# A change to a kernel

A Trainium2 kernel in raw Bass. Each change is traced through the code before it is run; then its result is given, and at the end why.

## The inputs

The reference program's inputs, by name, type and shape:

~~~text
x: float32 [100000, 64]
src: int32 [25000]
dst: int32 [25000]
edge_attr_3: float32 [25000, 3]
edge_weight: float32 [25000]
L0_gnn_w_proj: float32 [4, 64, 64]
L0_gnn_radial_score: float32 [4, 64]
L0_gnn_tangential_score: float32 [4, 64]
L0_gnn_radial_distance_scale: float32 []
L0_gnn_w_out: float32 [64, 64]
L1_gnn_nb_W: float32 [3, 64, 64]
L1_gnn_nb_b: float32 [3, 64]
L1_gnn_self_W: float32 [3, 64, 64]
L1_gnn_self_b: float32 [3, 64]
L1_gnn_att1_W: float32 [3, 128, 64]
L1_gnn_att1_b: float32 [3, 64]
L1_gnn_att2_W: float32 [3, 64, 1]
L1_gnn_att2_b: float32 [3, 1]
~~~

## The kernel

This version passes the check below. Parts that the changes do not touch are left out, as marked.

~~~python
from contextlib import ExitStack
import numpy as np
import concourse.bass as bass
from concourse import mybir
F32 = mybir.dt.float32
BF16 = mybir.dt.bfloat16
I32 = mybir.dt.int32
ALU = mybir.AluOpType
ACT = mybir.ActivationFunctionType
AX = mybir.AxisListType
ds = bass.ds
P = 128
N, F = 100000, 64
E = 25000
HEADS, LAYERS = 4, 3
H8 = 2 * HEADS
GAMMA, ZETA = -0.45, 1.05
LN_EPS = 1e-5
TE = 126
T = 200
HT = T // 2
SLOTS = T * TE
C = 4
# ... lines 24 to 33 stand in the diff
HALF = N // 2
COLS = 98
OFFSET = 1 << 23
FLIP = -2147483648 + 32767
NOWHERE = 2.0e6
FAR = 1.0e6
T1 = 196
# ... lines 41 to 48 left out
HUGE = 3.4028234663852886e38
HC = 16
KC = 13
TS16 = HC * KC
SCAN = KC * TE
RW = 8
DCH = 96
DEPTH = 6
# ... lines 57 to 63 stand in the diff
TAILP = (N - P * RW * DCH) // (2 * RW)
assert P * RW * DCH + 2 * RW * TAILP == N
def build(nc, a, out):
    ctx = ExitStack()
    with ctx:
        def sb(name, shape, dt=F32):
            return ctx.enter_context(nc.sbuf_tensor(name, shape, dt))
# ... lines 71 to 77 left out
        rowe_d = dram("row_of_edge", (1, T * P), BF16)
        dstf_d = dram("dst_float", (SORT, 1))
        run_d = dram("run_flags", (1, TS16 * TE + 1), BF16)
        same0_d = dram("same_as_before0", (1, T * 128 + 128), BF16)
# ... lines 82 to 90 left out
        big = sb("big", [P, T, ROWF])
        big1, big2, LG = big[:, :, 0:F], big[:, :, F + H8:ROWF], big[:, :, F:F + H8]
        regs = sb("regs", [P, T * F])
        den = sb("den", [P, 9 * RW * F + 192])
        flat_big = big[:, :, :].rearrange("p t f -> p (t f)")
        b1, b2 = flat_big[:, 0:T * F], flat_big[:, T * F:2 * T * F]
        dX, dC, dQ = [[den[:, k * 512:(k + 1) * 512].rearrange("p (r f) -> p r f", f=F) for k in ks]
                      for ks in (range(DEPTH), (DEPTH, DEPTH), range(DEPTH + 1, DEPTH + 3))]
        dstat = sb("dstat", [P, 2, 3, RW])
        KA, KB = b1[:, 0:512], b1[:, 512:1024]
        NI = b1[:, 1024:1536].bitcast(I32)
# ... lines 102 to 120 left out
        NXr = b2[0:RB1, 2000:2258]
        EX, EXr = b2[0:RB1, 2300:2556], b2[0:RB1, 2600:2856]
        NP, EP = b2[0:RB1, 2900:3158], b2[0:RB1, 3200:3456]
        SC, SN = b2[0:RB1, 3500:3756], b2[0:RB1, 3800:4056]
        FULL = b2[0:RB1, 4060:4061]
        N48 = b2[0:RB1, 4061:4062]
        SMB = b2[0:RB1, 4100:4228].bitcast(BF16)
        PIX = [b2[0:RB1, 4300 + k * RB1:4300 + (k + 1) * RB1] for k in range(2)]
        PADZ = b1[0:3, 9700:9700 + PADS // 6].bitcast(BF16)
        HM = b2[0:RB1, 8996:8998]
        T2 = b2[0:RB1, 9000:9256]
        EQ = [b2[0:RB1, 9300 + k * 256:9556 + k * 256] for k in range(2)]
        STEPM = b2[0:RB1, 9820:9820 + RB1]
        scat_i = [sb(f"scat_i{o}", [P, n_], I32) for o, n_ in enumerate((T, T1))]
# ... lines 135 to 138 left out
        stepn = b2[:, 1700:1956].bitcast(I32)
# ... lines 140 to 146 left out
        own0, far0 = [Gf[:, k * T:(k + 1) * T].bitcast(I32) for k in range(2)]
        wz = Gf[:, 2 * T:4 * T].rearrange("p (t r) -> p t r", r=2)
        col_e = Gf[:, 4 * T:5 * T]
        w_e = b2[:, 8300:8300 + SW]
        wr = b2[:, 10600:10600 + SW]
        DSTC = b2[:, 10000:10000 + 2 * SW]
        EHR = b2[0:HT, 4500:4628].bitcast(BF16).rearrange("r (q j) -> r q j", j=128)
        PAY = b2[:, 4700:4700 + T].bitcast(I32)
        GR = regs[:, 0:DEEP * 8 * F].rearrange("p (r c d f) -> p r c d f", c=C, d=2, f=F)
        GE = [[regs[:, 6600 + (2 * k + h) * 256:6856 + (2 * k + h) * 256].bitcast(BF16) for h in range(2)] for k in range(2)]
        EIDS = [regs[:, 7624 + k * 256:7880 + k * 256].bitcast(BF16) for k in range(2)]
        SQH = [[regs[:, 8136 + (2 * k + h) * 256:8392 + (2 * k + h) * 256].bitcast(BF16) for h in range(2)] for k in range(2)]
        LT = regs[:, 9160:9160 + 588].bitcast(BF16).rearrange("p (h k j) -> p h k j", h=2, k=3)
        PICK0 = [regs[:, 9760 + k * COLS:9760 + (k + 1) * COLS] for k in range(2 * C)]
        SRCF = late[:, 2 * T:2 * T + 4 * C]
# ... lines 162 to 174 stand in the diff
        PICKD = [regs[:, 9040 + k * COLS:9040 + (k + 1) * COLS] for k in range(C)]
        LTD = regs[:, 11200:11200 + 2 * COLS].bitcast(BF16).rearrange("p (h k j) -> p h k j", h=2, k=2)
        EPH = late[0:RB1, 0:P].bitcast(BF16)
        EPI = late[0:RB1, P:P + 256].bitcast(I32)
        SQn = den[:, 0:SCAN]
        SAME = regs[:, 1024:1024 + SCAN // 2 + 1].bitcast(BF16)[:, 0:SCAN + 1]
        NEG = regs[:, 3160:3160 + SCAN + 1]
        SL = regs[:, 6320:6320 + SCAN]
        SP_ = regs[:, 9480:9480 + SCAN]
        ccol = sb("ccol", [P, 8])
        carr = den[0:1, 2400:3168]
        FULLR = den[0:1, 2000:2000 + P]
        far = b1.rearrange("p (u f) -> p u f", f=F)[:, 0:T1, :]
        ownT = b2[:, 0:SL1 // 2]
        sameB = regs[:, 0:SL1 // 4 + 1].bitcast(BF16)
        eX = [regs[:, 6400 + k * 512:6912 + k * 512].rearrange("p (r f) -> p r f", f=F) for k in range(DEPTH)]
        SQR = [regs[0:RB1, 6400 + k * 512:6912 + k * 512] for k in range(2)]
        GEQ = [regs[0:RB1, 7424 + k * 256:7680 + k * 256].bitcast(BF16) for k in range(2)]
        PICKS = [regs[:, 7936 + k * 256:8192 + k * 256] for k in range(C)]
        RISE = regs[0:RB1, 8960:9345].bitcast(BF16)
        TAB = regs[:, 9500:9884].bitcast(BF16).rearrange("p (k j) -> p k j", k=3)
        LR = [[regs[:, 6400 + b * 768 + n_ * 256:6656 + b * 768 + n_ * 256].rearrange("p (k f) -> p k f", f=F) for n_ in range(3)] for b in range(2)]
        LR.append([t_.rearrange("p c d f -> p (c d) f") for t_ in (G[:, 0, 2:4], G[:, 1, 2:4], XC[:, 0, 2:4])])
        wb = regs[:, 9900:10668].rearrange("p (k l f) -> p k l f", k=2, l=LAYERS)
        at1 = regs[:, 10668:11436].rearrange("p (k l f) -> p k l f", k=2, l=LAYERS)
        at2 = regs[:, 11436:11874].rearrange("p (l f) -> p l f", l=LAYERS)
        QI = [regs[:, 11880 + k * T1:11880 + (k + 1) * T1].bitcast(I32) for k in range(3)]
        far_r = regs[:, 12468:12468 + T1]
        ER = regs[0:RB1, 12670:12798].bitcast(BF16).rearrange("r (q j) -> r q j", q=2)
        FT = [den[:, b * 256:(b + 1) * 256] for b in range(2)]
        F12 = [den[:, 512 + b * 512:1024 + b * 512] for b in range(2)]
        HH = [den[:, 1536 + b * 256:1792 + b * 256] for b in range(2)]
# ... lines 207 to 209 left out
        PICK = [den[:, 1024 + k * 256:1280 + k * 256] for k in range(C)]
        Z = [den[:, 2048 + b * 256:2304 + b * 256].rearrange("p (k f) -> p k f", f=F) for b in range(2)]
        REST, QROW = den[0:RB1, 2816:3072], den[0:RB1, 3072:3328]
        MR, PF, PB_, MT, DEGR = [den[0:RB1, 2560 + k * 256:2816 + k * 256] for k in range(5)]
        B1, B2, CARF, CARB = [den[0:1, 3840 + k * 100:3840 + k * 100 + RB1] for k in range(4)]
        X2 = den[0:1, 4240:4242]
        SUM = [G[:, b, 0:2].rearrange("p c d f -> p (c d) f") for b in range(2)]
        link, linkR, full, A1, A2r = [sb(n_, [1, RB1]) for n_ in ("link", "linkR", "full", "both_full", "both_fullR")]
# ... lines 218 to 224 left out
        row_of = sb("row_of", [P, 1])
        one_c = sb("one_c", [P, 1])
        perm1 = VAL1[:, :].bitcast(I32)
        rise = sb("rise", [RB1, 256])
        starts = sb("starts", [RB1, 1])
        smr = sb("smr", [RB1, 257])
# ... lines 231 to 240 stand in the diff
        rscale = sb("rscale", [P, 1])
        wT = b1[0:F, 11100:11100 + 512]
        ident = sb("ident", [P, P])
        eps_c = sb("eps_c", [P, 1])
        bank = [ctx.enter_context(nc.psum_tensor(f"bank{i}", [P, 512], F32)) for i in range(8)]
        rowstat = bank[7][:, 0:4 * RW].rearrange("p (k s r) -> p k s r", k=2, r=RW)
        s = {}
        def signal(name):
            if name not in s:
                s[name] = sem(name)
            return s[name]
# ... lines 252 to 258 left out
        def flat8(t_, b):
            return t_[:, b].rearrange("p c d f -> p (c d f)")
        def pair_major(t_):
            return t_[:, 0:T1].rearrange("p (c h q) -> p q h c", q=2, h=2)
        def by_pair(t_):
            return t_.rearrange("p (q h) f -> p q h f", h=2)
        def by_half(t_):
            return t_.rearrange("p (h q) f -> p q h f", h=2)
        def early(c):
            return isinstance(c, int) and c < 2
        def tiles(c, shift=0):
            return slice(c * C + shift, c * C + shift + C) if isinstance(c, int) else ds(c * C + shift, C)
        def one(c, k):
            return slice(c * C + k, c * C + k + 1) if isinstance(c, int) else ds(c * C + k, 1)
        def bc(ap, n):
            return ap.unsqueeze(len(ap.shape)).broadcast_to([*ap.shape, n])
# ... lines 275 to 282 left out
        RUN_A, RUN_B, RUN_C = [(name, ids) for name, ids in zip("abc", RUN_IDS)]
        def lane(tag, c):
            if tag is RUN_A:
                return ("a0", (c + 1) // 2) if c == 0 or c % 2 else ("a1", c // 2 - 1)
            return ("a0", NCH + c + (len(RUN_B[1]) if tag is RUN_C else 0))
# ... lines 288 to 305 left out
        def run_first(v, tag, c):
            n, (X_, C_, _, st), (name, i) = run_parts(tag, c), run_buf(tag, c), lane(tag, c)
# ... lines 308 to 311 left out
        def run_second(v, tag, c):
            n, (_, _, Q_, st), (name, i) = run_parts(tag, c), run_buf(tag, c), lane(tag, c)
            v.wait_ge(signal(f"{name}_sq"), i + 1)
            v.tensor_reduce(st[0:n, 1], Q_[0:n], AX.X, ALU.add).then_inc(signal(f"{name}_var"), 1)
        def run_third(v, tag, c):
            n, (X_, C_, _, st), (name, i) = run_parts(tag, c), run_buf(tag, c), lane(tag, c)
            v.wait_ge(signal(f"{name}_std"), i + 1)
            v.reciprocal(run_scale(tag, c)[0:n], st[0:n, 2])
            v.drain()
            if tag is RUN_A:
                v.scalar_tensor_tensor(C_[0:n], centred(c)[0:n], 0.0, bc(st[0:n, 2], F), ALU.max, ALU.mult).then_inc(signal("dn_free"), 1)
# ... lines 323 to 326 left out
        def run_square(s_, tag, c):
            n, (X_, C_, Q_, st), (name, i) = run_parts(tag, c), run_buf(tag, c), lane(tag, c)
# ... lines 329 to 334 left out
        def run_root(s_, tag, c):
            n, (X_, C_, _, st), (name, i) = run_parts(tag, c), run_buf(tag, c), lane(tag, c)
            s_.wait_ge(signal(f"{name}_var"), i + 1)
            s_.activation(st[0:n, 2], st[0:n, 1], ACT.Sqrt, bias=eps_c[0:n, :], scale=1.0 / F).then_inc(signal(f"{name}_std"), 1)
        def centred(d):
            return bank[(3, 6)[d % 2]][:, :].rearrange("p (r f) -> p r f", f=F)
        def dense_turn(pe, d):
# ... lines 342 to 344 left out
            for q in range(4):
                ins = pe.transpose(bank[(2, 7)[d % 2]][:, q * P:(q + 1) * P], run_rows(RUN_A, d)[:, 2 * q:2 * q + 2, :].rearrange("p r f -> p (r f)"), ident[:, :])
# ... lines 347 to 375 left out
        def run_sp(sp, tag, src, dst):
# ... lines 377 to 382 left out
            run_stored(sp, tag)
        def run_stored(eng, tag):
            n = len(tag[1])
            for c in range(n - DEPTH, n):
                eng.wait_ge(signal(f"da_out{c % DEPTH}"), run_need(tag, c))
# ... lines 388 to 406 left out
        def look_sp(sp, e):
            if e < NCH:
                if e >= 2:
                    sp.wait_ge(signal("look_hot"), e - 1)
                sp.dma_start(EIDS[e % 2], rowe_d[:, C * P * e:C * P * (e + 1)].broadcast_to([P, C * P])).then_inc(signal(f"q_in{e % 2}"), 16)
# ... lines 412 to 423 left out
        def look_pe(pe, e):
            if e < NCH:
# ... lines 426 to 429 left out
                for k in range(C):
                    o_ = bank[4 + k // 2][:, (k % 2) * 2 * COLS:(k % 2 + 1) * 2 * COLS]
                    for h in range(2):
                        for part in range(2):
                            pe.matmul(o_, GE[b][h][:, k * P:(k + 1) * P], LT[:, h, part, :], start=(h + part == 0), stop=False)
                        ins = pe.matmul(o_[:, COLS:], GE[b][h][:, k * P:(k + 1) * P], LT[:, h, 2, COLS:], start=False, stop=(h == 1))
# ... lines 436 to 450 left out
        def pairs_sp(sp):
            sp.wait_ge(signal("row_out"), 16)
            for e in range(AHEAD + 2):
# ... lines 454 to 459 left out
            for c in range(NCH):
                if c == NCH - 5:
                    sp.wait_ge(signal("g_own"), 40)
                    sp.dma_start(SAME, at(run_d, 0, [[0, H8], [SCAN, HC], [1, SCAN + 1]])).then_inc(signal("scan_ids"), 16)
                look_sp(sp, c + AHEAD + 2)
# ... lines 465 to 471 left out
            run_stored(sp, RUN_A)
# ... lines 473 to 495 left out
            return (16 * C) * (c // FARS + 1)
        def pairs(ap):
            return ap.rearrange("p c f -> p (c f)")
        def L0_sp(sp):
            sp.wait_ge(signal("sm_alpha"), 1)
            def mask(c):
# ... lines 502 to 508 stand in the diff
            for e in range(2):
                seek_dst_sp(sp, e)
            for c in range(NCH):
                if 2 <= c < NCH - 2:
                    mask(c + 2)
                for e in seeks(c):
                    seek_dst_sp(sp, e + 2)
        WHELD = 32
        WUP = bank[2][:, :].rearrange("p (c x) -> p c x", x=C * HEADS)
        BTc = den[:, 3200:3200 + TS16 * HEADS].rearrange("p (c x) -> p c x", x=C * HEADS)
        LOOKED = range(FETCHED, NC1)
        def seeks(c):
            return range(min(c, SPAN) * len(LOOKED) // SPAN, min(c + 1, SPAN) * len(LOOKED) // SPAN)
        def seek_dst_sp(sp, e):
            if e < len(LOOKED):
                if e >= 2:
                    sp.wait_ge(signal("look_hot"), NCH + e - 1)
                sp.dma_start(EIDD[e % 2], rowd_d[:, C * P * LOOKED[e]:C * P * (LOOKED[e] + 1)].broadcast_to([P, C * P])).then_inc(signal(f"q_in{e % 2}"), 16)
# ... lines 527 to 553 left out
        def L0_pool(g, top):
            run_stored(g, RUN_A)
# ... lines 556 to 573 left out
        def row_carry(v, n_, is_max):
            last, frst = [bank[2][0:1, k * P:(k + 1) * P] for k in range(2)]
# ... lines 576 to 586 left out
            v.wait_ge(signal("ends_row"), n_ + 2)
            if is_max:
# ... lines 589 to 593 left out
                v.tensor_tensor(B_[:, 0:m], B_[:, 0:m], last[:, 0:m], ALU.add)
                v.tensor_tensor(B2_[:, 0:m], B2_[:, 0:m], frst[:, 1:128], ALU.add)
                op0, op1 = ALU.add, ALU.max
            else:
# ... lines 598 to 600 left out
                v.tensor_tensor(B_[:, 0:m], B_[:, 0:m], last[:, 0:m], ALU.mult)
# ... lines 602 to 607 left out
            v.wait_ge(signal("carry_col"), n_ + 1)
            v.tensor_copy(ccol[:, 5:7], bank[2][:, 256:258])
            v.drain()
        def L0_dve(v):
            def scored(c):
                v.wait_ge(signal("g_lg"), c + 1)
                v.tensor_tensor(LG[:, tiles(c), :].rearrange("p c (r h) -> p c r h", h=HEADS),
                                bank[c % 2][:, C * F:C * F + C * H8].rearrange("p (c r h) -> p c r h", c=C, h=HEADS),
                                bc(wz[:, tiles(c), :], HEADS), ALU.add).then_inc(signal("g_row"), 1)
# ... lines 617 to 620 left out
            for e in range(AHEAD):
                look_dve(v, e)
            for c in range(NCH):
                b = c % 2
                d0, d1 = dense_of_step(c)
                look_dve(v, c + AHEAD)
# ... lines 627 to 637 left out
                if c:
                    scored(c - 1)
                norm_third(v, "g", c, b)
                if c >= 2:
                    v.wait_ge(signal("g_copy"), c - 1)
                    v.wait_ge(signal("g_tp"), c - 1)
                v.tensor_tensor(VS[:, b], XC[:, b, :, 1, :], XC[:, b, :, 0, :], ALU.subtract).then_inc(signal("g_dl"), 1)
                v.tensor_tensor(big2[:, tiles(c), :], rows[:, :, 0, :], XC[:, b, :, 0, :], ALU.add).then_inc(signal("g_own"), 1)
            v.wait_ge(signal("scan_ids"), 16)
            v.tensor_copy(ccol[:, 2:3], SAME[:, 0:1])
            v.tensor_copy(ccol[:, 3:4], SAME[:, SCAN:SCAN + 1])
# ... lines 649 to 660 stand in the diff
            v.wait_ge(signal("sm_in"), 4)
            v.wait_ge(signal("ends_row"), 1)
            segment_ends(v, SL, ALU.add, ALU.max, LOW, NEG)
            row_carry(v, 0, True)
            v.tensor_tensor_scan(SP_, NEG[:, 0:SCAN], SL, ccol[:, 5:6], ALU.add, ALU.max)
            v.drain()
# ... lines 667 to 676 left out
            v.tensor_tensor(SP_, SP_, SQn, ALU.add)
            v.drain()
            v.tensor_tensor(SP_, SP_, SL, ALU.subtract)
            v.drain()
            v.reciprocal(SP_, SP_)
            v.memset(MB[0][:, 0:1], 0.0)
# ... lines 683 to 692 stand in the diff
                    n = min(WHELD, NCH - c)
                    v.tensor_copy(WUP[:, 0:n, :], BTc[:, c:c + n, :])
                    v.drain()
                if not early(c):
                    v.wait_ge(signal("dn_tp"), len(RUN_A[1]) + 2 * (c - 1))
                v.tensor_tensor(Zs[b], big1[:, tiles(c), :].unsqueeze(2).broadcast_to([P, C, HEADS, F]),
                                bc(WUP[:, c % WHELD, :].rearrange("p (t h) -> p t h", h=HEADS), F), ALU.mult).then_inc(signal("m_z"), 1)
            def scan(c):
# ... lines 701 to 719 stand in the diff
            v.wait_ge(signal("g_copy"), NCH)
            weigh(0, 0, 0)
            for i in range(NCH + 4):
                if i + 1 < NCH:
                    weigh(i + 1, (i + 1) % 2, (i + 1) // 2)
                if 0 <= i - 2 < NCH:
# ... lines 726 to 736 left out
        def L0_act(s_):
            s_.wait_ge(signal("scores_c"), 2)
            for e in range(AHEAD + 2):
# ... lines 740 to 749 left out
            for c in range(NCH):
# ... lines 751 to 760 left out
                look_act(s_, c + AHEAD + 2)
# ... lines 762 to 765 left out
            SLk = SL.rearrange("q (k e) -> q k e", e=TE)
            for q in range(4):
                n_ = min(4, KC - 4 * q)
                s_.wait_ge(signal("sm_t"), q + 1)
                s_.activation(SLk[:, 4 * q:4 * q + n_, :], bank[q % 2][:, 0:n_ * P].rearrange("q (k e) -> q k e", e=P)[:, :, 0:TE], ACT.Copy).then_inc(signal("sm_in"), 1)
            s_.wait_ge(signal("sm_sub"), 1)
            s_.activation(SL, SL, ACT.Exp).then_inc(signal("sm_exp"), 1)
            def out_t(c):
                b = c % 2
                for q in range(2):
                    n_ = 2 * c + q
                    s_.wait_ge(signal("dn_tp"), len(RUN_A[1]) + n_ + 1)
                    s_.activation(ZTs[b][:, q * 512:(q + 1) * 512], bank[n_ % 2][:, :], ACT.Copy).then_inc(signal("dn_ev"), 1)
# ... lines 779 to 782 left out
        def L0_pe(pe):
            pe.wait_ge(signal("scores_c"), 2)
            pe.wait_ge(signal("look_table"), 2)
            for e in range(AHEAD + 1):
# ... lines 787 to 789 left out
            def turn_pairs(c):
# ... lines 791 to 794 left out
                for q in range(C // 2):
                    ins = pe.transpose(bank[b][:, q * P:(q + 1) * P], pairs(VS[:, b, 2 * q:2 * q + 2, :]), ident[:, :])
                ins.then_inc(signal("g_tp"), 1)
            def score(c):
                b = c % 2
                pe.wait_ge(signal("g_dt"), c + 1)
                for q in range(C // 2):
                    ins = pe.matmul(bank[b][:, C * F + q * 2 * H8:C * F + (q + 1) * 2 * H8], pairs(TS[:, b, 2 * q:2 * q + 2, :]), A2[:, :], start=True, stop=True)
                ins.then_inc(signal("g_lg"), 1)
            for c in range(NCH):
# ... lines 805 to 811 left out
                look_pe(pe, c + AHEAD + 1)
# ... lines 813 to 817 left out
            for k in range(3):
                ins = pe.matmul(bank[7][0:1, k * P:(k + 1) * P], ccol[:, 2 + k:3 + k], ident[:, :], start=True, stop=True)
            ins.then_inc(signal("ends_row"), 1)
            pe.wait_ge(signal("sm_lg"), 1)
            for k in range(KC):
# ... lines 823 to 825 left out
                ins = pe.transpose(bank[q % 2][:, (k % 4) * P:(k % 4 + 1) * P], LGP[:, k * P:(k + 1) * P], ident[:, :])
                if k % 4 == 3 or k == KC - 1:
                    ins.then_inc(signal("sm_t"), 1)
            for n_ in range(2):
                pe.wait_ge(signal("ends_up"), n_ + 2)
                for k in range(2):
                    ins = pe.matmul(bank[2][0:1, k * P:(k + 1) * P], ccol[:, k:k + 1], ident[:, :], start=True, stop=True)
                ins.then_inc(signal("ends_row"), 1)
                pe.wait_ge(signal("carry_row"), n_ + 1)
                for k in range(2):
                    ins = pe.matmul(bank[2][:, 256 + k:257 + k], carr[0:1, k * P:(k + 1) * P], ident[0:1, 0:1], start=True, stop=True)
                ins.then_inc(signal("carry_col"), 1)
# ... lines 838 to 847 stand in the diff
                pe.wait_ge(signal("m_z"), c + 1)
                for q in range(2):
                    n_ = 2 * c + q
                    if n_ >= 2:
                        pe.wait_ge(signal("dn_ev"), len(RUN_A[1]) + n_ - 1)
                    for k in range(C):
                        ins = pe.transpose(bank[n_ % 2][:, k * P:(k + 1) * P], Zs[b][:, k, 2 * q:2 * q + 2, :].rearrange("p h f -> p (h f)"), ident[:, :])
                    ins.then_inc(signal("dn_tp"), 1)
            def project(c):
                b = c % 2
                pe.wait_ge(signal("dn_ev"), len(RUN_A[1]) + 2 * c + 2)
# ... lines 859 to 865 stand in the diff
                pe.wait_ge(signal("n_safe"), c + 1)
# ... lines 867 to 873 stand in the diff
                    seek_dst_pe(pe, e)
            staged(NCH, [(0, turn_weighed), (1, project), (3, out_proj), (2, seek)])
        def order1_tiles_sp(sp):
            sp.wait_ge(signal("decoded1"), 1)
            sp.dma_start(at(same_d, 0, [[256, RB1], [1, 256]]), SMB).then_inc(signal("flags1"), 16)
            sp.dma_start(cross_d, smr[48:49, 256:257]).then_inc(signal("flags1"), 16)
        def rows_in(k):
            return PAIRS_IN + 16 * C * len(range(k, FETCHED, RING))
# ... lines 882 to 884 left out
        def ahead(g, use, order, issue):
            for i, c in enumerate(order):
# ... lines 887 to 898 left out
        def looked_at(l, lag):
            at_ = [LOOKUPS[l][j - lag] if j >= lag else 0 for j in range(len(LOOKUPS[l]))]
            return lambda i: [j for j, step in enumerate(at_) if step == i]
# ... lines 902 to 914 left out
        def L1_pool(g, top):
            for c in range(NC1):
# ... lines 917 to 919 left out
                for k in range(C):
                    for d, ix in enumerate((own_i, far_i)):
# ... lines 922 to 957 left out
        def L1_sp(sp):
# ... lines 959 to 964 left out
            for r in range(2):
                half = slice(r * F, (r + 1) * F)
                for k in range(2):
                    sp.dma_start(wb[half, k, :, half], a[("L1_gnn_nb_W", "L1_gnn_self_W")[k]].rearrange("l i o -> i l o")).then_inc(signal("weights1_in"), 16)
                    sp.dma_start(at1[half, k, :, half], a["L1_gnn_att1_W"][:, k * F:(k + 1) * F, :].rearrange("l i o -> i l o")).then_inc(signal("weights1_in"), 16)
                sp.dma_start(at2[half, :, 48 + 49 * r:49 + 49 * r], a["L1_gnn_att2_W"].rearrange("l f o -> f l o"), allow_slow_non_contiguous=True).then_inc(signal("weights1_in"), 16)
# ... lines 971 to 973 left out
            for c in range(NC1 + 1):
                for e in sought(c):
                    if e < NC1:
                        if e >= 2:
                            sp.wait_ge(signal("f_ge"), e - 1)
                        sp.dma_start(SQR[e % 2], q_d[:, C * P * e:C * P * (e + 1)].broadcast_to([RB1, C * P])).then_inc(signal(f"q_in{e % 2}"), 16)
# ... lines 980 to 989 left out
            for l in range(LAYERS):
                def spread(j, l=l):
# ... lines 992 to 994 left out
                    sp.dma_start(RB[b], row_d[:, C * P * c:C * P * (c + 1)].broadcast_to([P, C * P])).then_inc(signal(f"o_ids{b}"), 16)
# ... lines 996 to 998 left out
                def load(c):
# ... lines 1000 to 1003 left out
                    for n_ in range(2):
                        sp.dma_start(LR[b][1 + n_], sums_of(xt_d[n_], c)).then_inc(signal(f"q2_ld{b}"), 16)
                if l < 2:
# ... lines 1007 to 1016 left out
                    run_sp(sp, (RUN_B, RUN_C)[l], x1_d, out)
# ... lines 1018 to 1021 left out
        def L1_dve(v):
# ... lines 1023 to 1066 left out
            for l in range(LAYERS):
                rowsum_dve(v, l)
                aggregate_dve(v, l)
                if l < 2:
                    v.wait_ge(signal("s_bt"), NC1 * (l + 1))
                    v.wait_ge(signal("q_out"), NC1 * (l + 1))
                    for i in range(NC1):
                        for c in REVERSED[2 * i:2 * i + 2]:
                            lo, hi = 2 * P * c, 2 * P * (c + 1)
                            v.drain()
# ... lines 1077 to 1085 stand in the diff
                v.wait_ge(signal("f_mm"), 2 * e - 2)
            v.tensor_scalar(GEQ[e % 2], SQR[e % 2], starts[:, 0:1], None, ALU.is_ge).then_inc(signal("f_ge"), 1)
        def found(v, e):
            for h in range(2):
                v.wait_ge(signal("f_mm"), 2 * e + h + 1)
                for k in (2 * h, 2 * h + 1):
                    u = C * e + k
# ... lines 1093 to 1140 left out
        def rowsum_dve(v, l):
# ... lines 1142 to 1152 left out
            last, frst = bank[7][0:1, 0:RB1], bank[7][0:1, 128:128 + RB1]
            m = RB1 - 1
            v.tensor_tensor(B1[:, 0:m], link[:, 1:RB1], last[:, 0:m], ALU.mult)
# ... lines 1156 to 1162 left out
            v.tensor_tensor(X2, X2, last[:, 48::49], ALU.add)
# ... lines 1164 to 1195 left out
        def aggregate_dve(v, l):
# ... lines 1197 to 1214 left out
            def scan(c):
                lo, hi = 2 * P * c, 2 * P * (c + 1)
# ... lines 1217 to 1219 left out
                v.tensor_tensor_scan(ownT[:, lo:hi], sameB[:, lo:hi], bank[c % 2][:, 0:256], ownT[:, lo - 1:lo] if c else 0.0, ALU.mult, ALU.add).then_inc(signal("s_scan"), 1)
# ... lines 1221 to 1238 left out
        def L1_act(s_):
            for l in range(LAYERS):
# ... lines 1241 to 1263 left out
                dense = [(0, lambda i, l=l: run_act_step(s_, (RUN_B, RUN_C)[l - 1], i))] if l else []
# ... lines 1265 to 1285 left out
        def L1_pe(pe):
            pe.wait_ge(signal("weights1_in"), 16 * 10)
            pe.wait_ge(signal("q_made"), 1)
            for q in range(2):
                ins = pe.transpose(bank[7][0:RB1, q * P:(q + 1) * P], far_c[:, q * RB1:(q + 1) * RB1], ident[:, :])
            ins.then_inc(signal("rows_turned"), 1)
            pe.wait_ge(signal("q_made"), 2)
            def seek(i):
# ... lines 1294 to 1306 left out
                if i == FOUND + 1:
                    pe.wait_ge(signal("pos_split"), 1)
                    for q in range(2):
                        ins = pe.transpose(bank[7][0:RB1, q * P:(q + 1) * P], far_r[:, q * RB1:(q + 1) * RB1], ident[:, :])
                    ins.then_inc(signal("rows_turned"), 1)
            for l in range(LAYERS):
                order = order_of(l)
                def turn(i, l=l, order=order):
# ... lines 1315 to 1317 left out
                    if l == 0:
                        pe.wait_ge(signal("h_xc"), c + 1)
                        for q in range(4):
                            ins = pe.transpose(bank[tb(l, i)][:, q * P:(q + 1) * P], flat8(XC, b)[:, q * P:(q + 1) * P], ident[:, :])
                    else:
                        pe.wait_ge(signal(f"ring{i % RING}"), ring_need(l, i))
                        for q in range(2):
                            ins = pe.transpose(bank[tb(l, i)][:, (2 + q) * P:(3 + q) * P], far[:, C * c + 2 * q:C * c + 2 * q + 2, :].rearrange("p h f -> p (h f)"), ident[:, :])
# ... lines 1326 to 1350 left out
                pe.matmul(bank[7][0:1, 0:RB1], PF[:, 255:256], ident[0:RB1, 0:RB1], start=True, stop=True)
                pe.matmul(bank[7][0:1, 128:128 + RB1], PB_[:, 0:1], ident[0:RB1, 0:RB1], start=True, stop=True).then_inc(signal("r_x"), 1)
                pe.wait_ge(signal("r_carry"), 2 * l + 1)
                pe.matmul(bank[7][0:RB1, 256:257], CARF, ident[0:1, 0:1], start=True, stop=True)
                pe.matmul(bank[7][0:RB1, 257:258], CARB, ident[0:1, 0:1], start=True, stop=True).then_inc(signal("r_x"), 1)
                pe.wait_ge(signal("r_val"), l + 1)
                for q in range(2):
                    ins = pe.transpose(bank[7][:, 260 + q * RB1:260 + (q + 1) * RB1], MT[:, q * P:(q + 1) * P], ident[0:RB1, 0:RB1])
# ... lines 1359 to 1371 left out
                def turn_z(c, l=l):
# ... lines 1373 to 1376 left out
                    for q in range(2):
                        ins = pe.transpose(bank[b][:, q * P:(q + 1) * P], Z[b][:, 2 * q:2 * q + 2, :].rearrange("p h f -> p (h f)"), ident[:, :])
                    ins.then_inc(signal("z_t"), 1)
                def turn_back(c, l=l):
# ... lines 1381 to 1386 left out
                    if c == NC1 - 1:
                        pe.wait_ge(signal("s_last"), 2 * l + 1)
                        pe.matmul(bank[6][:, 480:481], SWAP[:, :], ownT[:, SL1 // 2 - 1:SL1 // 2], start=True, stop=True).then_inc(signal("s_swap"), 1)
                        pe.wait_ge(signal("s_last"), 2 * l + 2)
                    for q in range(2):
                        ins = pe.transpose(bank[6 + b][:, q * P:(q + 1) * P], ownT[:, 256 * c + q * P:256 * c + (q + 1) * P], ident[:, :])
# ... lines 1393 to 1398 left out
        def _(sp):
            sp.wait_ge(signal("pads_set"), 1)
            full, per = E // (2 * COLS), 2 * COLS
            halves = lambda t_: t_.rearrange("p (h j) -> p h j", j=P)[:, :, 0:COLS]
            for o, name in enumerate(("dst", "src", "edge_weight")):
                t_, landed = (NI[:, o * SW:(o + 1) * SW], "ids_in") if o < 2 else (w_e, "e_in")
                sp.dma_start(halves(t_)[0:full], a[name][0:full * per].rearrange("(p h j) -> p h j", h=2, j=COLS)).then_inc(signal(landed), 16)
                for h in range(2):
                    lo, hi = full * per + h * COLS, min(full * per + (h + 1) * COLS, E)
                    sp.dma_start(t_[full:full + 1, h * P:h * P + hi - lo], a[name][lo:hi].rearrange("(p j) -> p j", p=1)).then_inc(signal(landed), 16)
# ... lines 1409 to 1411 left out
            for r in range(2):
                half = slice(r * F, (r + 1) * F)
                sp.dma_start(wp4[half], wpj.rearrange("h f g -> f h g")).then_inc(wi, 16)
                sp.dma_start(wm[half], wpj.rearrange("(q r) f g -> r f q g", r=2)[r]).then_inc(wi, 16)
                sp.dma_start(wo[half, half], wout).then_inc(wi, 16)
                for k in range(2):
                    sp.dma_start(bias1[half, k, :], a[("L1_gnn_nb_b", "L1_gnn_self_b")[k]].rearrange("l f -> f l"), allow_slow_non_contiguous=True).then_inc(wi, 16)
                sp.dma_start(bias2[half, :], a["L1_gnn_att1_b"].rearrange("l f -> f l"), allow_slow_non_contiguous=True).then_inc(wi, 16)
                sp.dma_start(rsT[:, r * HEADS:(r + 1) * HEADS], a[("L0_gnn_radial_score", "L0_gnn_tangential_score")[r]].rearrange("h f -> f h"), allow_slow_non_contiguous=True).then_inc(wi, 16)
# ... lines 1421 to 1426 left out
            sp.dma_start(TR[:, 0:254].rearrange("r (h j) -> r h j", h=2).bitcast(F32),
                         at(key_d, 0, [[TE, HT], [HT * TE, 2], [1, 127]])).then_inc(signal("keys_back"), 16)
# ... lines 1429 to 1433 left out
            sp.dma_start(at(run_d, 1, [[TE, HT], [HT * TE, 2], [1, TE]]), SM0[:, :, 0:TE]).then_inc(signal("nodes_out"), 16)
            sp.dma_start(at(same0_d, 1, [[128, HT], [HT * 128, 2], [1, 128]]), SM0).then_inc(signal("nodes_out"), 16)
            sp.dma_start(at(run_d, 1 + T * TE, [[PADS // 3, 3], [1, PADS // 3]]), PADZ).then_inc(signal("nodes_out"), 16)
# ... lines 1437 to 1444 left out
        def _(v):
            v.memset(w_e, 0.0)
            v.memset(Gf[:, 2 * T:4 * T], 0.0)
# ... lines 1448 to 1453 left out
            v.memset(wo[:, :], 0.0)
# ... lines 1455 to 1490 left out
            cur, oth = KA, KB
            v4 = cur.rearrange("p (g q) -> p g q", q=4)[:, :, 2:4]
            v.drain()
            v.tensor_scalar(v4, v4, -1.0, None, ALU.mult)
            def exchange(cur, oth, d):
                x = cur.rearrange("p (g t d) -> p g t d", t=2, d=d)
                y = oth.rearrange("p (g t d) -> p g t d", t=2, d=d)
                v.drain()
# ... lines 1499 to 1518 stand in the diff
                if k <= 6:
                    w = 1 << k
                    m = cur.rearrange("p (g q) -> p g q", q=4 * w)[:, :, w:3 * w]
                    v.tensor_scalar(m, m, -1.0, None, ALU.mult)
                elif k == 7:
                    m = cur.rearrange("p (g q) -> p g q", q=256)
                    v.tensor_scalar(m[:, :, 0:128], m[:, :, 0:128], SG[:, 0:1], None, ALU.mult)
                    v.tensor_scalar(m[:, :, 128:256], m[:, :, 128:256], SG[:, 7:8], None, ALU.mult)
                elif k <= 13:
                    v.tensor_scalar(cur, cur, SG[:, k:k + 1], None, ALU.mult)
                elif k == 14:
                    v.tensor_scalar(cur, cur, SG[:, 6:7], None, ALU.mult)
            if cur is not KA:
                v.tensor_copy(KA, cur)
            v.drain().then_inc(signal("sorted"), 1)
            by_row_of = lambda t_: t_.rearrange("p (h j) -> p h j", j=P)[:, :, 0:COLS]
            srcs, wt, rest_s, rest_w = [by_row_of(t_) for t_ in (DSTC[:, SW:2 * SW], w_e, T1t[:, 0:SW], wr)]
            v.wait_ge(signal("e_in"), 16 * 3)
# ... lines 1537 to 1543 stand in the diff
            v.tensor_copy(LT[:, :, 0, 0:COLS], srcs)
            v.tensor_copy(LT[:, :, 0, COLS:], wt)
            v.drain()
            v.tensor_tensor(rest_s, srcs, LT[:, :, 0, 0:COLS], ALU.subtract)
            v.tensor_tensor(rest_w, wt, LT[:, :, 0, COLS:], ALU.subtract)
            v.drain()
            v.tensor_copy(LT[:, :, 1, 0:COLS], rest_s)
# ... lines 1551 to 1572 left out
            v.tensor_copy(Et[:, :, 0:TE], D2[:, 0:254].rearrange("r (q j) -> r q j", j=127)[:, :, 0:TE])
# ... lines 1574 to 1576 left out
            v.tensor_copy(EHR[:, :, 0:TE], D1[:, 0:254].rearrange("r (q j) -> r q j", j=127)[:, :, 0:TE])
# ... lines 1578 to 1585 left out
            v.tensor_copy(NTt[:, :, 0:TE], ND[:, :, 0:TE])
            v.tensor_copy(NTt[:, :, TE:TE + 1], ND[:, :, 0:1])
            v.tensor_copy(NTt[:, :, TE + 1:TE + 2], ND[:, :, TE - 1:TE])
            v.tensor_tensor(NE, ND[:, :, 0:TE], ND[:, :, 1:TE + 1], ALU.not_equal)
            v.drain()
            v.tensor_scalar(SM0[:, :, 0:TE], NE, -1.0, 1.0, ALU.mult, ALU.add)
            v.tensor_scalar(SIt[:, :, 0:TE], NE, -FAR, FAR, ALU.mult, ALU.add)
            v.drain()
            v.tensor_tensor(SIt[:, :, 0:TE], SIt[:, :, 0:TE], ND[:, :, 0:TE], ALU.add)
# ... lines 1595 to 1610 left out
            v.tensor_copy(scat_i[0][:, 0:T], bank[1][:, 0:T])
            v.tensor_scalar(own0, bank[0][:, 0:T], float(N - 1), None, ALU.min)
            v.tensor_copy(PAY, bank[2][:, 0:T])
# ... lines 1614 to 1641 left out
            v.tensor_copy(STEPM[:, 0:1], ident[0:RB1, 0:1])
            v.tensor_tensor(STEPM[:, 1:RB1], ident[0:RB1, 1:RB1], ident[0:RB1, 0:RB1 - 1], ALU.subtract)
# ... lines 1644 to 1656 left out
            v.tensor_tensor(CM, CM, ident[:, :], ALU.add)
# ... lines 1658 to 1673 left out
        def _(s_):
# ... lines 1675 to 1677 left out
            s_.activation(A2[0:F, 0:H8], bank[7][0:F, 0:H8], ACT.Copy)
            s_.activation(A2[F:P, H8:], bank[7][F:P, 0:H8], ACT.Copy).then_inc(signal("scores_c"), 1)
# ... lines 1680 to 1683 left out
        def _(pe):
            pe.wait_ge(signal("iotas"), 1)
            pe.wait_ge(signal("weights_in"), 16 * 16)
            for h in range(HEADS):
                ins = pe.transpose(bank[6][0:F, h * P:(h + 1) * P], wp4[:, h, :], ident[:, :])
            ins.then_inc(signal("scores_t"), 1)
            pe.wait_ge(signal("scores_c"), 1)
            for h in range(H8):
                ins = pe.matmul(bank[7][:, h:h + 1], wT[:, (h % HEADS) * P:(h % HEADS + 1) * P], rsT[:, h:h + 1], start=True, stop=True)
            ins.then_inc(signal("scores_t"), 1)
            for turn in range(1, 8):
                src = (KA, KB)[end_side[7 + turn - 1]]
                pe.wait_ge(signal("turn_in"), 2 * turn - 1)
                for q in range(4):
                    ins = pe.transpose(bank[0][:, q * P:(q + 1) * P], src[:, q * P:(q + 1) * P], ident[:, :])
                ins.then_inc(signal("turned"), 1)
                src = (KA, KB)[mid_side[turn - 1]]
                pe.wait_ge(signal("turn_in"), 2 * turn)
                for q in range(4):
                    ins = pe.transpose(bank[1][:, q * P:(q + 1) * P], src[:, q * P:(q + 1) * P], ident[:, :])
                ins.then_inc(signal("turned"), 1)
            pe.wait_ge(signal("natural1"), 1)
            for o_, t_, r_ in ((bank[3][0:RB1, 0:258], NX, NXr), (bank[4][0:RB1, 0:256], EX, EXr)):
                pe.matmul(o_, PIX[0], t_, start=True, stop=False)
                ins = pe.matmul(o_, PIX[1], r_, start=False, stop=True)
            ins.then_inc(signal("natural1"), 1)
            pe.wait_ge(signal("decoded"), 1)
            for n_, t_ in enumerate((NTt, SIt, Et)):
                for h in range(2):
                    ins = pe.transpose(bank[n_][:, h * HT:(h + 1) * HT], t_[:, h, :], ident[0:HT, 0:HT])
            ins.then_inc(signal("tiles_turned"), 1)
            pe.wait_ge(signal("decoded1"), 1)
            for n_, t_ in enumerate((SC, EP, NP[:, 1:257])):
                for q in range(2):
                    pe.transpose(bank[3 + n_][:, q * RB1:(q + 1) * RB1], t_[:, q * P:(q + 1) * P], ident[0:RB1, 0:RB1])
            for n_, t_ in enumerate((smr[:, 0:1], FULL, smr[:, 256:257])):
                ins = pe.matmul(bank[5][0:1, 200 + n_ * RB1:200 + (n_ + 1) * RB1], t_, ident[0:RB1, 0:RB1], start=True, stop=True)
# ... lines 1721 to 1727 left out
        def _(g):
# ... lines 1729 to 1733 left out
            g.memset(ident[:, :], 0.0)
            g.memset(SWAP[:, :], 0.0)
# ... lines 1736 to 1739 left out
            g.affine_select(ident[:, :], ident[:, :], [[-1, P]], ALU.not_equal, 1.0, base=0, channel_multiplier=1)
            g.affine_select(SWAP[:, 0:F], SWAP[:, 0:F], [[-1, F]], ALU.not_equal, 1.0, base=-F, channel_multiplier=1)
            g.affine_select(SWAP[:, F:P], SWAP[:, F:P], [[-1, F]], ALU.not_equal, 1.0, base=0, channel_multiplier=1)
# ... lines 1743 to 1763 left out
            staged(NCH, [(0, fetch_own), (LEAD, fetch_far)])
# ... lines 1765 to 1775 left out
            for c in range(FETCHED):
# ... lines 1777 to 1799 left out
~~~

## The check

Each version is built for the chip and then run in the instruction-level simulator with its race detector on. The run must end, and the outputs must be finite and agree with the reference within bounds. A version can fail by a data race, a semaphore race, a deadlock, NaN or inf, wrong values, a read of memory that it has not written, or a refusal by the build. The simulator fills memory that was never written with NaN and refuses most reads of bytes that still belong to an earlier tile.

## Change 1, to the kernel above

~~~diff
--- before.py
+++ after.py
@@ -24,10 +24,10 @@
 NCH = T // C
 RING = 5
 DEEP = 12
-LEAD = 8
+LEAD = 3
 FARS = 3
 ROWF = 2 * F + H8
-AHEAD = 4
+AHEAD = 2
 PAIRS_IN = 16 * T // RING
 SORT = 32768
 SW = SORT // P
@@ -57,7 +57,7 @@
 SPAN = NCH - 2
 PADS = (TS16 - T) * TE
 RUN_IDS = [[*range(DCH + 2)], [*range(49)], [*range(49, DCH + 2)]]
-FETCHED = 20
+FETCHED = 16
 BROUGHT = [c for c in range(1, T1 // C) if c % 5 in (0, 3)]
 def dense_of_step(c):
     return (2 * c - 1 if c else 0, 2 * c if 0 < c < NCH - 1 else None)
@@ -162,13 +162,13 @@
         hotb = sb("hotb", [P, 4])
         Zs = [t_[:, :, :, :, :].rearrange("p b c d f -> p (b c d f)").rearrange("p (c h f) -> p c h f", c=C, f=F) for t_ in (G, XC)]
         ZTs = [SQ[:, :, :, :, :].rearrange("p b c d f -> p (b c d f)"), den[:, 1024:2048]]
-        LGP = regs[:, 9480:9480 + TS16 * H8]
+        LGP = regs[:, 8000:8000 + TS16 * H8]
         BT = den[:, 3200:3200 + TS16 * HEADS].rearrange("p (t h) -> p t h", h=HEADS)
-        MB = [regs[0:F, k * 256:(k + 1) * 256].bitcast(BF16) for k in range(4)]
+        MB = [regs[:, k * 256:(k + 1) * 256].bitcast(BF16) for k in range(4)]
         XT = [regs[:, o:o + 512] for o in (10544, 11528)]
         CM = regs[:, 11400:11528]
-        GH = [den[0:F, 2048 + k * 512:2560 + k * 512] for k in range(2)]
-        CARRY = [den[0:F, 4100 + k:4101 + k] for k in range(2)]
+        GH = [den[:, 2048 + k * 512:2560 + k * 512] for k in range(2)]
+        CARRY = [den[:, 4100 + k:4101 + k] for k in range(2)]
         EIDD = [regs[:, 2048 + k * 256:2304 + k * 256].bitcast(BF16) for k in range(2)]
         GED = [[regs[:, 4800 + (2 * k + h) * 256:5056 + (2 * k + h) * 256].bitcast(BF16) for h in range(2)] for k in range(2)]
         SQD = [[regs[:, 8000 + (2 * k + h) * 256:8256 + (2 * k + h) * 256].bitcast(BF16) for h in range(2)] for k in range(2)]
@@ -231,10 +231,12 @@
         SWAP = sb("SWAP", [P, P])
         tiny_c = sb("tiny_c", [P, 1])
         wp4 = b2[:, 8600:8600 + HEADS * F].rearrange("p (h f) -> p h f", f=F)
-        wm = sb("wm", [P, 2, F])
+        wm = b2[:, 11000:11128].rearrange("p (q f) -> p q f", f=F)
+        wm2 = sb("wm2", [P, 2, 2, F])
+        wo2 = sb("wo2", [P, F])
         rsT = sb("rsT", [F, H8])
         A2 = sb("A2", [P, 2 * H8])
-        wo = sb("wo", [P, P])
+        wo = b2[:, 11200:11328]
         bias1 = sb("bias1", [P, 2, LAYERS])
         bias2 = sb("bias2", [P, LAYERS])
         bias3 = sb("bias3", [P, LAYERS])
@@ -502,7 +504,7 @@
                 if c >= 4:
                     sp.wait_ge(signal("n_scan"), c - 3)
                 lo = 0 if c else 1
-                sp.dma_start(MB[c % 4][:, lo:], same0_d[:, 512 * c + lo:512 * c + 512].broadcast_to([F, 512 - lo])).then_inc(signal(f"n_mask{c % 4}"), 16)
+                sp.dma_start(MB[c % 4][:, lo:], same0_d[:, 512 * c + lo:512 * c + 512].broadcast_to([P, 512 - lo])).then_inc(signal(f"n_mask{c % 4}"), 16)
             for c in range(4):
                 mask(c)
             sp.wait_ge(signal("tables_out"), 48)
@@ -649,12 +651,12 @@
             v.tensor_reduce(ccol[:, 4:5], SAME[:, 1:SCAN], AX.X, ALU.min)
             v.tensor_scalar(NEG, SAME, -1.0, -LOW, ALU.add, ALU.mult)
             v.drain().then_inc(signal("ends_up"), 1)
-            scored(NCH - 1)
-            v.memset(LGP, 0.0)
-            v.drain()
             last = HC - 1
             LPv = LGP.rearrange("p (k h c) -> p k h c", k=KC, h=H8)
+            v.memset(LPv[:, T - last * KC:, :, last], 0.0)
             v.tensor_copy(LPv[:, :, :, 0:last], LG[:, 0:last * KC].rearrange("p (c k) h -> p k h c", c=last))
+            scored(NCH - 1)
+            v.drain()
             v.tensor_copy(LPv[:, 0:T - last * KC, :, last], LG[:, last * KC:T])
             v.drain().then_inc(signal("sm_lg"), 1)
             run_stored(v, RUN_A)
@@ -683,10 +685,13 @@
             v.drain()
             v.tensor_tensor(SL, SL, SP_, ALU.mult).then_inc(signal("sm_alpha"), 1)
             BTv = BT.rearrange("p (c k) h -> p k h c", c=HC)
-            for q, n_ in enumerate((8, KC - 8)):
+            for q in range(4):
+                n_ = min(4, KC - 4 * q)
                 v.wait_ge(signal("sm_back"), q + 1)
-                B = bank[4 + q][0:TE, 0:n_ * F].rearrange("p (k h c) -> p k h c", h=HEADS, c=HC)
-                v.tensor_copy(BTv[0:TE, 8 * q:8 * q + n_], B)
+                B = bank[4 + q % 2][0:TE, 0:n_ * P].rearrange("p (k r h c) -> p k r h c", r=2, h=HEADS, c=HC)
+                v.tensor_copy(BTv[0:TE, 4 * q:4 * q + n_], B[:, :, 0])
+                v.drain()
+                v.tensor_tensor(BTv[0:TE, 4 * q:4 * q + n_], BTv[0:TE, 4 * q:4 * q + n_], B[:, :, 1], ALU.add).then_inc(signal("alpha_out"), 1)
             v.drain()
             def weigh(c, b, j):
                 if c % WHELD == 0:
@@ -701,19 +706,16 @@
                 b = c % 2
                 v.wait_ge(signal(f"n_mask{c % 4}"), 16 * (c // 4 + 1))
                 v.wait_ge(signal("m_mm"), c + 1)
-                v.tensor_tensor_scan(bank[4 + b][0:F, :], MB[c % 4], bank[4 + b][0:F, :], CARRY[1 - b] if c else 0.0, ALU.mult, ALU.add).then_inc(signal("n_scan"), 1)
+                v.tensor_tensor_scan(bank[4 + b][:, :], MB[c % 4], bank[4 + b][:, :], CARRY[1 - b] if c else 0.0, ALU.mult, ALU.add).then_inc(signal("n_scan"), 1)
                 v.drain()
             def guard(c):
                 b = c % 2
                 if c >= 2:
                     v.wait_ge(signal("n_proj"), c - 1)
-                RS = bank[4 + b][0:F, :]
+                RS = bank[4 + b][:, :]
                 v.tensor_copy(CARRY[b], RS[:, 511:512])
-                v.tensor_scalar(GH[b], RS, 0.0, HUGE, ALU.max, ALU.min)
+                v.tensor_scalar(GH[b], RS, 0.0, HUGE, ALU.max, ALU.min).then_inc(signal("n_safe"), 1)
                 v.drain()
-                v.tensor_scalar(RS, RS, 0.0, -HUGE, ALU.min, ALU.max)
-                v.drain()
-                v.tensor_tensor(GH[b], GH[b], RS, ALU.add).then_inc(signal("n_safe"), 1)
             def renew(c):
                 v.wait_ge(signal("n_proj"), c + 1)
                 v.tensor_tensor(big2[:, tiles(c), :], bank[6 + c % 2][:, 0:C * F].rearrange("p (c f) -> p c f", f=F), big2[:, tiles(c), :], ALU.add).then_inc(signal("n_rows"), 1)
@@ -838,10 +840,11 @@
             pe.wait_ge(signal("sm_alpha"), 1)
             SLk = SL.rearrange("q (k e) -> q k e", e=TE)
             for k in range(KC):
-                o_ = bank[4 + k // 8][0:TE, (k % 8) * F:(k % 8 + 1) * F]
-                pe.matmul(o_, SLk[:, k, :], ident[:, 0:F], start=True, stop=False)
-                ins = pe.matmul(o_, SLk[:, k, :], SWAP[:, 0:F], start=False, stop=True)
-                if k in (7, KC - 1):
+                q = k // 4
+                if q >= 2 and k % 4 == 0:
+                    pe.wait_ge(signal("alpha_out"), q - 1)
+                ins = pe.transpose(bank[4 + q % 2][0:TE, (k % 4) * P:(k % 4 + 1) * P], SLk[:, k, :], ident[:, :])
+                if k % 4 == 3 or k == KC - 1:
                     ins.then_inc(signal("sm_back"), 1)
             def turn_weighed(c):
                 b = c % 2
@@ -859,7 +862,7 @@
                 if c >= 2:
                     pe.wait_ge(signal("n_safe"), c - 1)
                 for q in range(2):
-                    ins = pe.matmul(bank[4 + b][0:F, :], wm[:, q, :], ZTs[b][:, q * 512:(q + 1) * 512], start=(q == 0), stop=(q == 1))
+                    ins = pe.matmul(bank[4 + b][:, :], wm2[:, q, :, :].rearrange("p s f -> p (s f)"), ZTs[b][:, q * 512:(q + 1) * 512], start=(q == 0), stop=(q == 1))
                 ins.then_inc(signal("m_mm"), 1)
             def out_proj(c):
                 b = c % 2
@@ -867,7 +870,7 @@
                 if c >= 2:
                     pe.wait_ge(signal("n_rows"), c - 1)
                 for k in range(C):
-                    ins = pe.matmul(bank[6 + b][:, k * F:(k + 1) * F], GH[b][:, k * P:(k + 1) * P], wo[0:F, 0:F], start=True, stop=True)
+                    ins = pe.matmul(bank[6 + b][:, k * F:(k + 1) * F], GH[b][:, k * P:(k + 1) * P], wo2[:, :], start=True, stop=True)
                 ins.then_inc(signal("n_proj"), 1)
             def seek(c):
                 for e in seeks(c):
@@ -1077,9 +1080,6 @@
                             v.tensor_tensor_scan(ownT[:, lo:hi][:, ::-1], sameB[:, lo + 1:hi + 1][:, ::-1], ownT[:, lo:hi][:, ::-1],
                                                  ownT[:, hi:hi + 1] if c < NC1 - 1 else 0.0, ALU.mult, ALU.max).then_inc(signal("h_own"), 1)
                         run_step(v, (RUN_B, RUN_C)[l], i)
-                if l == 1:
-                    run_stored(v, RUN_B)
-                    run_stored(v, RUN_C)
         def above(v, e):
             v.wait_ge(signal(f"q_in{e % 2}"), 16 * (NCH // 2 + len(LOOKED[e % 2::2]) + e // 2 + 1))
             if e >= 2:
@@ -1499,20 +1499,29 @@
                 v.tensor_tensor(y[:, :, 0, :], x[:, :, 0, :], x[:, :, 1, :], ALU.min)
                 v.tensor_tensor(y[:, :, 1, :], x[:, :, 0, :], x[:, :, 1, :], ALU.max)
                 return oth, cur
+            def exchange_turned(turned, cur, oth, d):
+                t_ = turned.rearrange("p (g t d) -> p g t d", t=2, d=d)
+                x = cur.rearrange("p (g t d) -> p g t d", t=2, d=d)
+                y = oth.rearrange("p (g t d) -> p g t d", t=2, d=d)
+                v.tensor_copy(x[:, :, 1, :], t_[:, :, 1, :])
+                v.drain()
+                v.tensor_tensor(y[:, :, 0, :], t_[:, :, 0, :], x[:, :, 1, :], ALU.min)
+                v.tensor_tensor(y[:, :, 1, :], t_[:, :, 0, :], x[:, :, 1, :], ALU.max)
+                return oth, cur
             turns = 0
             for k in range(1, 16):
                 if k >= 9:
                     v.drain().then_inc(signal("turn_in"), 1)
                     turns += 1
                     v.wait_ge(signal("turned"), 2 * turns - 1)
-                    v.tensor_copy(cur, bank[0][:, :])
-                    for st in range(k - 9, -1, -1):
+                    cur, oth = exchange_turned(bank[0][:, :], cur, oth, 1 << (k - 9))
+                    for st in range(k - 10, -1, -1):
                         cur, oth = exchange(cur, oth, 1 << st)
                     mid_side.append(0 if cur is KA else 1)
                     v.drain().then_inc(signal("turn_in"), 1)
                     v.wait_ge(signal("turned"), 2 * turns)
-                    v.tensor_copy(cur, bank[1][:, :])
-                for st in range(min(k, 8) - 1, -1, -1):
+                    cur, oth = exchange_turned(bank[1][:, :], cur, oth, 1 << 7)
+                for st in range((min(k, 8) if k < 9 else 7) - 1, -1, -1):
                     cur, oth = exchange(cur, oth, 1 << st)
                 end_side.append(0 if cur is KA else 1)
                 v.drain()
@@ -1537,7 +1546,10 @@
             v.wait_ge(signal("weights_in"), 16 * 16)
             v.tensor_scalar(DSTC, NF, float(N - 1), None, ALU.min)
             v.tensor_scalar(w_e, w_e, rscale[:, 0:1], -1.0, ALU.mult, ALU.mult)
-            v.tensor_scalar(wm[:, :, :], wm[:, :, :], 1.0 / HEADS, None, ALU.mult)
+            for k, sign in enumerate((1.0, -1.0)):
+                half = slice(k * F, (k + 1) * F)
+                v.tensor_scalar(wm2[:, :, k, :], wm[:, :, :], sign / HEADS, None, ALU.mult)
+                v.tensor_scalar(wo2[half, :], wo[half, half], sign, None, ALU.mult)
             v.tensor_scalar(hotb[:, 0:1], PI, -2.0, None, ALU.mult)
             v.drain().then_inc(signal("floats_made"), 1)
             v.tensor_scalar(hotb[:, 1:2], hotb[:, 0:1], -1.0, None, ALU.add)
~~~

### Trace

1. Hunks in order.
- Constants: `LEAD` 8→3, `AHEAD` 4→2, `FETCHED` 20→16 (far-gather lag, lookup lead, `LOOKED`, `rows_in`).
- Views: `LGP` moves from `regs` 9480 to 8000; `MB`, `GH`, `CARRY` widen from 64 to 128 partitions.
- `wm`, `wo` move to `b2` 11000 and 11200; `wm2`, `wo2` are new.
- `mask` broadcasts to P rows.
- Score staging: a partial memset of `LPv`, with `scored(NCH - 1)` after the first copy.
- Alpha return (Vector and Tensor sides): four groups on banks 4/5, new semaphore `alpha_out`.
- `scan`, `guard`, `project`, `out_proj` use 128 partitions.
- Two `run_stored` calls leave `L1_dve`.
- Sort: `exchange_turned` reads banks 0/1 directly.
- Weight preparation fills `wm2`, `wo2`.

2. Lookup lead. Vector handles `look_dve(c + 2)` at step c, Tensor `look_pe(c + 3)`, Scalar and SP e = c+4. The prologues print `AHEAD`, `AHEAD + 1`, `AHEAD + 2`, so the relative offsets are unchanged. Does SP's wait `g_own` ≥ 40 at c = 45 now block? Lookups up to e = 44+4 = 48 are already issued; Vector's chunk 39 needs only e ≤ 41. The wait is met, then e = 49 follows. `SAME` covers `regs` 1024..1844, ring slots 2 and 3 of `GR`, last held by chunks 38 and 39, both finished at 40.

3. `staged(NCH, [(0, fetch_own), (LEAD, fetch_far)])`. Far c needs lookup c, made at Vector step c−2, which needs far c−3 consumed, already issued earlier in the Pool queue. At Pool step c+3 the own gather runs three chunks ahead, inside 12 slots. No circle appears. The gather bodies are left out.

4. `FETCHED` = 16. `LOOKED` = range(16, 49), 33 entries; with SPAN 48, 33/48 < 1, so `seeks` gives at most one per step. The later `q_in` need uses `len(LOOKED[e % 2::2])`, giving 17 and 16, matching SP's increments. `rows_in` also derives its counts. Does the denser seeking tie SP in a circle? e is loaded where e−2 is sought, two or three steps earlier; at that step c' SP waits `n_scan` ≥ c'−1, for scan c'−2. Tensor seeks e in the stage two steps behind, with that projection long issued. The remaining seek bodies are left out; no cycle is visible.

5. `LGP`. HC·KC = 16·13 = 208, so `LGP` is 1664 columns, 8000..9664. It overlaps the tail of `EIDS[1]`, all `SQH`, and `LT` (9160..9748). Can one still be read when Vector writes? The last lookup, e = 49, ends in `look_dve(49)` at c = 47, whose result comes from the matmuls reading `GE` and `LT`, `GE` itself fed from `SQH` and `EIDS`. That result orders earlier readers. `SL` ends at 6320+1638 = 7958, below 8000. `SP_` begins at 9480, but is written after `sm_in` ≥ 4, hence after the transposes of `LGP`. `SQD` at 8000 is fed only by loads issued after `sm_alpha`. `XT[0]` at 10544 is no longer overlapped. This suspicion closes.

6. Is every `LGP` cell written? last = 15, last·KC = 195, T−195 = 5. The first copy fills c 0..14 from tiles 0..194; the second fills c = 15, k 0..4 from tiles 195..199; the memset fills c = 15, k 5..12. The first copy precedes `scored(49)`, which writes tiles 196..199, so it reads only finished tiles, and drains before it cover `scored(48)`. The `v.drain()` after `scored(49)` precedes the copy of 195..199.

7. Alpha return. Tensor increments `sm_back` after k = 3, 7, 11, 12: four, matching Vector's waits 1..4. Group 2 rewrites bank 4 after `alpha_out` ≥ 1, group 3 bank 5 after 2. Each increment sits on the add, the last reader, behind a drain after the copy. Thus Tensor and Vector never share a bank here, as the Trainium skill requires by bank × quadrant. The transposed 128 columns are (r, h, c) = 2·4·16; adding r = 0 and 1 reproduces the old `ident[:, 0:F]` plus `SWAP[:, 0:F]` sum. The add has one PSUM input. Group 3 has n_ = 1: 128 columns, k = 12. `project(0)` needs `m_z`, raised after all four reads and a drain.

8. Signed projection. `wm2[:, q]` flattens to 128 output columns: +W/4 then −W/4. Rows 64..127 of the bank hold the negative projection; the scan is linear and the mask is now loaded on all rows. `guard` clamps to [0, HUGE]: relu(x) above, relu(−x) below. `wo2` is +wo, −wo, so the K = 128 product is relu(x)·wo − relu(−x)·wo = x·wo. `MB[0][:, 0:1]` is memset on all 128 rows, and the DMA starts at column 1 for c = 0.

9. Who used the upper halves? `MB` covers `regs` 0..1024, `GR` slots 0 and 1, consumed before `sm_alpha`. `GH` at `den` 2048..3072 and `CARRY` at 4100 lie over dense buffers; `run_stored(v, RUN_A)` precedes them. `BT` ends at 4032, below 4100.

10. `n_safe` now rides on the clamp, with the `CARRY` copy just before it, not drained. Could `project(c+2)` overwrite the bank before that copy reads it? Both are Vector instructions; that queue is strict FIFO in the Trainium skill, and the copy is a one-column read ahead of a 512-column read. No dependency runs between the two, and the drain after the clamp guards the next scan's use of `CARRY`. `GH[b]` is rewritten after `n_proj` ≥ c−1, so `out_proj(c-2)` is finished.

11. `wm` and `wo` in `b2`: 11000..11128 and 11200..11328. Printed neighbours are `wr` (10600..10856) and `DSTC` (10000..10512); `wT` is in `b1`. Some views are left out. Vector waits `weights_in` ≥ 256 before making `wm2`, `wo2`; both halves of each source are loaded. The printed consumers now use only the new tensors. SBUF growth is 256+64−128−128 = 64 floats, 256 bytes; the total cannot be formed.

12. Sort. The turned exchange copies the t = 1 half to SBUF, drains, then takes min and max with one PSUM input each. For k = 9: d = 1, then no further stages, one exchange as before; for k = 15: d = 64, then st 5..0, seven as before. The second turn does d = 128 then st 6..0, eight as before. Thus `mid_side` and `end_side` keep their parity. The next `exchange` begins with a drain, and the bank is rewritten only after a drained `turn_in`.

13. Removed `run_stored(v, RUN_B/RUN_C)`. It guarded `eX` (`regs` 6400..9472), shared with `LR[0]`, `LR[1]`. SP's `run_sp` ends in `run_stored(sp, tag)` for both tags before layer 2, and the printed `LR` loads are SP's, signalled through `q2_ld`. A Vector write there following a load is thereby ordered. The remaining loads are left out.

14. Nothing printed fails. The riskiest new access is the `LGP` write over lookup buffers; it closes on `look_dve(v, c + AHEAD)` having consumed the last matmul. Second is dropping the Vector-side store wait, closed by `run_stored(sp, tag)`. The forecast is a pass, with residual doubt on left-out layer-2 loads.

Verdict before the run: it passes the check (chance of passing: 77 in 100).

### Result

The version passed the check. It also gave the right result on a Trainium2 chip.

## Why change 1 passed

A near version failed with a data race:

~~~text
RaceCondition: Single-core race (core 0)
READ(den) without proper synchronization with prior op WRITE(den) which is DVE instruction #1705, but this READ is only synchronized with DVE instructions through #1704.
Prior Instruction I-4956 : DVE TensorCopy out=[dt.float32@den_set+4100:[[4800, 128], [1, 1]]] in=[dt.float32@bank4_set+511:[[512, 128], [1, 1]]] 
[cut]
~~~

From that version to this one:

~~~diff
--- before.py
+++ after.py
@@ -716,4 +716,5 @@
                 v.tensor_copy(CARRY[b], RS[:, 511:512])
                 v.tensor_scalar(GH[b], RS, 0.0, HUGE, ALU.max, ALU.min).then_inc(signal("n_safe"), 1)
+                v.drain()
             def renew(c):
                 v.wait_ge(signal("n_proj"), c + 1)
~~~

The easiest place to break is the carry between chunks. `guard(c)` writes it with `v.tensor_copy(CARRY[b], RS[:, 511:512])`, and the next chunk's scan, on the same engine, takes `CARRY[1 - b]` as its initial value, which is the same column. The change shortened `guard`: the second clamp, one drain and the final add went, and `n_safe` moved to the first clamp. The `v.drain()` after that clamp stayed, and it now follows the copy with nothing else in `guard` or `scan` ordering it before the next scan.

The near version lacks exactly that drain. Its message names I-4956, a `TensorCopy` from `bank4_set+511` into `den_set+4100`. That is `CARRY[0]` copied from the last column of bank 4. It says a read is ordered only through DVE instruction #1704, while the copy is #1705. The reader's name is cut; likely it is the following `tensor_tensor_scan`. The drain inside `scan` stands before the copy, so it cannot cover it.

The deciding rule is from the message: Vector order alone does not synchronize a later read with the copy. The Trainium skill agrees that a same-engine read after a write needs ordering, but measured that one intervening Vector operation removes the stale read. The clamp intervenes here, so harm on a chip from the near version is unclear, and no chip run of it is shown.

The trace in hindsight. Step 10 decided it: it says "the drain after the clamp guards the next scan's use of `CARRY`", the line the near version lacks. The same step closed the early `n_safe` by FIFO queue order, an inference about completion; the simulator run reported no race there and the chip run gave the right result.

Steps 2 to 5 rested partly on left-out lookup, gather and seek bodies, and step 13 on left-out layer-2 loads. The pass settles these for the checked run: no deadlock, no race and no wrong value came from them. No space refusal came either, although the total could not be formed.

To carry over. When a Vector sequence is shortened, check each small value it leaves for a later Vector instruction, such as a scan carry, and find the explicit drain, or the wait that covers the write, that stands after its write and before that read.
